# A change to a kernel

A Trainium2 kernel in raw Bass. Each change is traced through the code before it is run; then its result is given, and at the end why.

## The kernel

This version passes the check below. Parts that the changes do not touch are left out, as marked.

~~~python
from contextlib import ExitStack
import concourse.bass as bass
from concourse import mybir
F32 = mybir.dt.float32
F32R = mybir.dt.float32r
F16 = mybir.dt.float16
I32 = mybir.dt.int32
ALU = mybir.AluOpType
ACT = mybir.ActivationFunctionType
AX = mybir.AxisListType
P = 128
EPS = 1e-5
TOP_K = 2
HALVES = 2
STATIC_TILES = HALVES
FAR = 1000
def gated_block(nc, x, ctx_rows, ctx_cols, g_xattn, g_ffn, w_gate, b_gate, w_e, b_e, out):
    B, Q, D = x.shape
    KV = ctx_rows.shape[1]
    E = w_gate.shape[2]
    H = w_e.shape[2]
    KD = D // P
    HB = H // 2
    N_TOK = B * Q
    HALF_B = B // HALVES
# ... lines 26 to 40 stand in the diff
            return es.enter_context(nc.semaphore(name))
        def sb(name, shape, dt=F32):
            return es.enter_context(nc.sbuf_tensor(name, shape, dt))
        hn_rows = nc.dram_tensor("hn_rows", [N_TOK, D], F32, kind="Internal").ap()
# ... lines 45 to 48 left out
        ident = sb("ident", [P, P])
        before = sb("before", [Q, Q], F16)
        ones = sb("ones", [Q, Q], F16)
        iota_slot = sb("iota_slot", [Q, P], F16)
        iota_col = sb("iota_col", [Q, COLS], F16)
        expert_base = [sb(f"expert_base{h}", [Q, E]) for h in range(HALVES)]
        expert_no = sb("expert_no", [Q, TOP_K, E])
        tok_far = sb("tok_far", [Q, B])
        own_row = sb("own_row", [P, 1])
# ... lines 58 to 63 stand in the diff
        wg = sb("wg", [P, KD, E])
        bg = sb("bg", [P, E])
        gx = sb("gx", [P, 1])
        gf = sb("gf", [P, 1])
        tgx = sb("tgx", [P, 1])
# ... lines 69 to 80 stand in the diff
        neg_half = sb("neg_half", [Q, 2])
        guess = sb("guess", [Q, 2])
        guess_sq = sb("guess_sq", [Q, 2])
# ... lines 84 to 94 left out
        chosen_sum = [sb(f"chosen_sum{h}", [Q, E], F16) for h in range(HALVES)]
        skip = sb("skip", [Q, E])
# ... lines 97 to 99 left out
        slot_i = sb("slot_i", [Q, TOP_K], I32)
        slot_col_i = sb("slot_col_i", [Q, TOP_K], I32)
        slot_row_i = sb("slot_row_i", [Q, TOP_K], I32)
# ... lines 103 to 105 left out
        tok_col = sb("tok_col", [Q, TOP_K, COLS], F16)
        over_sum = sb("over_sum", [1, E])
        over_f = sb("over_f", [1, E])
        over_i = sb("over_i", [1, E], I32)
# ... lines 110 to 112 left out
        wh = [sb("wh0", [P, KD, H], F32R), None]
        stack, (raw0,) = region([("raw0", [P, KD, H], F32)])
        stack.close()
        wl = [sb("wl0", [P, KD, H], F32R), None]
        xg = [sb(f"xg{t}", [P, D]) for t in range(2)]
        xh = [sb(f"xh{t}", [P, KD, P], F32R) for t in range(2)]
        xl = [sb(f"xl{t}", [P, KD, P], F32R) for t in range(2)]
        hn = sb("hn", [Q, D])
# ... lines 121 to 124 left out
        stack2, (ctx0, ctx1, probsT, qn, _) = region([
            ("ctx0", [P, len(KV_T), D], F32), ("ctx1", [P, len(KV_T), D], F32), ("probsT", [P, len(KV_T), Q], F32),
            ("qn", [Q, D], F32), ("gap1", [P, (32768 - 2 * len(KV_T) * D * 4 - len(KV_T) * Q * 4 - D * 4 - 32) // 4], F32)])
        stack3, (x_all,) = region([("x_all", [Q, B, D], F32)])
# ... lines 129 to 131 left out
        stack, (raw1,) = region([("raw1", [P, KD, H], F32)])
        stack.close()
        wl[1] = sb("wl1", [P, KD, H], F32R)
# ... lines 135 to 143 stand in the diff
        ps = [es.enter_context(nc.psum_tensor(f"ps{j}", [P, 2 * 512], F32)) for j in range(4)]
        att_ps = ps[0][0:Q, 0:D]
        hT_ps = [ps[1][:, 0:512], ps[1][:, 512:1024]]
        logit_ps = ps[1][0:Q, 512 + 400:512 + 400 + E]
        qT_ps = [ps[2][:, 0:512], ps[1][:, 0:512]]
        score_ps = ps[2][0:Q, 512:512 + KV]
        slot_ps = ps[3][:, 0:COLS]
# ... lines 151 to 157 stand in the diff
            return ps[(2, 0)[n]] if n < 2 else ps[3 if n % 2 == 0 else 2]
        s_const0 = sem("const_filled")
        s_const = sem("const_ready")
# ... lines 161 to 191 left out
        s_rank_read = sem("ranks_read")
        s_sum = sem("chosen_summed")
        s_count = sem("counts_ready")
# ... lines 195 to 200 stand in the diff
        s_zero = sem("spare_rows_zeroed")
        s_wh = sem("w_high_ready")
        s_wl = sem("w_low_ready")
        s_wfree = sem("w_used")
        s_gath = [sem(f"gathered{t}") for t in range(2)]
# ... lines 206 to 211 left out
        s_half_row = sem("half_rows_named")
        s_last = sem("last_halves_multiplied")
        s_added = [sem(f"y_added{t}") for t in range(2)]
# ... lines 215 to 222 stand in the diff
        o_added = sem("over_y_added")
        def wait_apart(eng, semaphore, value):
            if not isinstance(value, int):
                value = eng.to_reg(value)
            eng.wait_ge(s_const, 1)
            eng.wait_ge(semaphore, value)
        def overs(eng, e):
            return (eng.value_load(tile_table[0:1, 0, e:e + 1], min_val=0, max_val=OVER),
                    eng.value_load(tile_table[0:1, 1, e:e + 1], min_val=0, max_val=OVER * E))
# ... lines 232 to 244 left out
        def _(sp):
            def load_x(b):
                sp.dma_start(x_all[:, b, :], x[b, :, :]).then_inc(s_x[b - 1], 16)
            def load_keys(b):
                for h in range(2):
                    ks = slice(h * KD // 2, (h + 1) * KD // 2)
# ... lines 251 to 253 left out
            def load_bias(e):
                sp.dma_start(bias[e % 2][:, :], b_e[e, :].partition_broadcast(P)).then_inc(s_bias[e % 2], 16)
# ... lines 256 to 287 left out
        def _(pe):
            def turn_queries(b):
# ... lines 290 to 292 left out
                for g in range(2):
                    for j in range(4):
                        mm = nc.tensor.transpose(qT_ps[g][:, j * Q:(j + 1) * Q],
                                                 qn[:, (4 * g + j) * P:(4 * g + j + 1) * P], ident[0:Q, 0:Q])
                    mm.then_inc(s_qT, 1)
            def scores(b):
                pe.wait_ge(s_qTe, 2 * b + 2)
                for k in range(KD):
                    if k % (KD // 2) == 0:
                        pe.wait_ge(s_kT[b % 2][k // (KD // 2)], 16 * (b // 2 + 1))
                    mm = nc.tensor.matmul(score_ps, qT[:, k, :], kT[b % 2][:, k, :], start=(k == 0), stop=(k == KD - 1))
                mm.then_inc(s_scores, 1)
            def turn_probs(b):
# ... lines 306 to 308 left out
                for a, (first, rows) in enumerate(KV_T):
                    mm = nc.tensor.transpose(probsT_ps[0:rows, a * Q:(a + 1) * Q], probs[:, first:first + rows],
                                             ident[0:Q, 0:Q])
                mm.then_inc(s_pT, 1)
            ATT = 2 * len(KV_T)
            def attend(b, first=0, end=ATT):
                if first == 0:
# ... lines 316 to 318 left out
                for i in range(first, end):
# ... lines 320 to 322 left out
                    rows = KV_T[a][1]
                    mm = nc.tensor.matmul(att_ps[:, n * 512:(n + 1) * 512], probsT[0:rows, a, :],
                                          ctx_t[b % 2][0:rows, a, n * 512:(n + 1) * 512],
                                          start=(a == 0), stop=(a == LAST))
                if end == ATT:
                    mm.then_inc(s_att, 1)
            def turn_hidden(b):
# ... lines 330 to 332 left out
                for g in range(2):
                    for j in range(4):
                        mm = nc.tensor.transpose(hT_ps[g][:, j * Q:(j + 1) * Q],
                                                 hn[:, (4 * g + j) * P:(4 * g + j + 1) * P], ident[0:Q, 0:Q])
                    mm.then_inc(s_hT, 1)
            def logits(b):
# ... lines 339 to 341 left out
                for k in range(KD):
                    mm = nc.tensor.matmul(logit_ps, hnT[:, k, :], wg[:, k, :], start=(k == 0), stop=(k == KD - 1))
                mm.then_inc(s_logit_ps, 1)
            def ranks(b):
                first = b % HALF_B == 0
                pe.wait_ge(s_chosen, b + 1)
                pe.wait_ge(s_pTe, min(b + 3, B))
                mm = nc.tensor.matmul(rank_ps, before[:, :], chosen[:, :], start=True, stop=first)
                if not first:
                    pe.wait_ge(s_sum, b)
                    mm = nc.tensor.matmul(rank_ps, ones[:, :], chosen_sum[b // HALF_B][:, :], start=False, stop=True)
                mm.then_inc(s_rank, 1)
            def counts(half):
                pe.wait_ge(s_sum, HALF_B * (half + 1))
                nc.tensor.matmul(count_ps, ones[:, :], chosen_sum[half][:, :], start=True, stop=True
                                 ).then_inc(s_count, 1)
# ... lines 358 to 364 stand in the diff
                mm.then_inc(s_slots, 1)
            def turn_rows(into, rows):
                for k in range(KD):
                    mm = nc.tensor.transpose(into[:, k * P:(k + 1) * P], rows[:, k * P:(k + 1) * P], ident[:, :])
                return mm
            def turn_tile(n):
                pe.wait_ge(s_gath[n % 2], 16 * (n // 2 + 1))
# ... lines 372 to 375 left out
                turn_rows(xT_ps(n), xg[n % 2]).then_inc(s_xT, 1)
            HH, HL, LH = 0, 1, 2
            def multiply(high, low, p, k, into, products, first, last, parts=(0, 1)):
                for c in products:
                    rows, weights = ((high, wh[p]), (high, wl[p]), (low, wh[p]))[c]
                    for n in parts:
                        mm = nc.tensor.matmul(into[:, n * HB:(n + 1) * HB], rows[:, k, :],
                                              weights[:, k, n * HB:(n + 1) * HB],
                                              start=(k == 0 and c == first), stop=(k == KD - 1 and c == last))
                return mm
# ... lines 386 to 399 stand in the diff
                    wait_apart(pe, s_xl, PLACE[e, 1] + 1)
                    turn_over(over_before, 0)
            def overflow(e, over, over_before):
                with pe.If(over > 0):
                    multiply_over(e, over_before, 0)
                    with pe.If(over > 1):
                        with pe.Fori(1, OVER) as j:
                            with pe.If(over > j):
# ... lines 408 to 436 left out
            for k in range(KD):
                pe.wait_ge(s_wl, k + 1)
                tile(0, k, (HH, HL), None)
# ... lines 440 to 451 left out
            for k in range(KD):
                mm = tile(0, k, (LH,), LH)
# ... lines 454 to 457 left out
            mm.then_inc(s_mm, 1)
            pe.wait_ge(s_xl, 2)
            for k in range(KD):
                pe.wait_ge(s_wh, KD + k + 1)
                tile(1, k, (HH, LH), None)
# ... lines 463 to 465 left out
            for k in range(KD):
                pe.wait_ge(s_wl, KD + k + 1)
                mm = tile(1, k, (HL,), HL)
                if k == 3:
                    turn_tile(2)
                if k == 4:
                    pe.wait_ge(s_table, 1)
                    over, over_before = overs(pe, 0)
                    first_over(0, over, over_before)
            mm.then_inc(s_mm, 1)
            for n in range(2, N_TILES):
                e, half = ORDER[n]
                if half == 1:
                    overflow(e, over, over_before)
                if n + 1 < N_TILES and ORDER[n + 1][1] == 1:
                    over, over_before = overs(pe, ORDER[n + 1][0])
# ... lines 482 to 486 left out
                if n + 1 == N_TILES:
                    for part in range(2):
                        for k in range(KD):
                            mm = multiply(xh[n % 2], xl[n % 2], e % 2, k, y_ps(n), (HH, HL, LH), HH, LH, (part,))
                        mm.then_inc(s_last, 1)
                    break
                for k in range(KD):
                    if half == 0:
                        pe.wait_ge(s_wl, KD * e + k + 1)
                    mm = tile(n, k)
                    if half == 1:
                        mm.then_inc(s_wfree, 1)
                    if n + 1 < N_TILES:
                        if k == 2:
                            turn_tile(n + 1)
                        if k == 5 and ORDER[n + 1][1] == 1:
                            first_over(ORDER[n + 1][0], over, over_before)
                if half == 0:
                    mm.then_inc(s_mm, 1)
        @block.scalar
        def _(act):
            def normalise(dst, b, column_no, done):
                nc.scalar.activation(dst[:, :], x_all[:, b, :], ACT.Identity, bias=shift[:, column_no:column_no + 1],
# ... lines 510 to 521 left out
            def evacuate_turned(b, turned, banks, dst, done):
                for g in range(2):
                    act.wait_ge(turned, 2 * b + g + 1)
                    nc.scalar.activation(dst[:, 4 * g:4 * g + 4, :].rearrange("p k q -> p (k q)"),
                                         banks[g][:, 0:4 * Q], ACT.Copy).then_inc(done, 1)
            def evacuate_probs(b):
                act.wait_ge(s_pT, b + 1)
                rows = KV_T[LAST][1]
                nc.scalar.activation(probsT[:, 0:LAST, :].rearrange("p a q -> p (a q)"), probsT_ps[:, 0:LAST * Q],
                                     ACT.Copy)
                nc.scalar.activation(probsT[0:rows, LAST, :], probsT_ps[0:rows, LAST * Q:(LAST + 1) * Q], ACT.Copy
                                     ).then_inc(s_pTe, 1)
            def exponentials(b):
# ... lines 535 to 538 left out
                nc.scalar.activation(probs[:, :], score_ps, ACT.Exp, bias=neg_max[:, :], accum_out=prob_sum[:, :]
                                     ).then_inc(s_probs, 1)
            def split_weights(e, k):
                act.wait_ge(s_raw[e % 2][k], 16 * (e // 2 + 1))
                nc.scalar.activation(wh[e % 2][:, k, :], raw[e % 2][:, k, :], ACT.Copy).then_inc(s_wh, 1)
            def split_rows(high, turned):
                return nc.scalar.activation(high[:, :, :].rearrange("p k m -> p (k m)"), turned[:, :], ACT.Copy)
            def split_tile(n):
# ... lines 547 to 549 left out
                split_rows(xh[n % 2], xT_ps(n)).then_inc(s_xh, 1)
            def wait_multiplied(eng, n):
                e, half = ORDER[n]
                if half == 0:
# ... lines 554 to 562 stand in the diff
                             ).then_inc(s_ctx[b % 2][0], 16)
                act.dma_start(ctx_t[b % 2][0:rows, LAST, :], ctx_rows[b, first:KV, :]).then_inc(s_ctx[b % 2][1], 16)
            normalise_query(0)
# ... lines 566 to 573 left out
            nc.scalar.mul(tgf_half[:, :], tgf[:, :], 1.0 / TOP_K).then_inc(s_tgf, 1)
# ... lines 575 to 599 left out
            for k in range(KD):
                split_weights(1, k)
            split_tile(2)
# ... lines 603 to 609 stand in the diff
                    with act.If(over > 1):
# ... lines 611 to 617 stand in the diff
                    split_weights(w, k)
                if n + 1 < N_TILES:
                    split_tile(n + 1)
# ... lines 621 to 627 stand in the diff
        def _(dve):
            steps = [0]
            def link(ins):
                steps[0] += 1
                ins.then_inc(s_dve, 1)
                dve.wait_ge(s_dve, steps[0])
# ... lines 634 to 636 left out
            def measure_query(b):
                if b > 0:
                    dve.wait_ge(s_x[b - 1], 16)
                for h in range(2):
                    if b == 0:
                        dve.wait_ge(s_x0[h], 16)
                    last = measure(b, 1, h)
                return last
            def norm(call, last, first_col, end_col):
                cols = slice(first_col, end_col)
                link(last)
                for c in range(first_col, end_col):
                    last = nc.vector.bn_aggr(mean_var[:, c, :], stats[:, c, :, :])
                link(last)
                nc.vector.tensor_scalar(var_eps[:, cols], mean_var[:, cols, 1], EPS, None, ALU.add).then_inc(s_var, 1)
                dve.wait_ge(s_var, call + 1)
                link(nc.vector.tensor_scalar(neg_half[:, cols], var_eps[:, cols], -0.5, None, ALU.mult))
                dve.wait_ge(s_root, call + 1)
                link(nc.vector.tensor_tensor(guess_sq[:, cols], guess[:, cols], guess[:, cols], ALU.mult))
                link(nc.vector.tensor_tensor(guess_sq[:, cols], guess_sq[:, cols], neg_half[:, cols], ALU.mult))
# ... lines 657 to 660 left out
                link(nc.vector.scalar_tensor_tensor(out=inv_std[:, cols], in0=guess_sq[:, cols], scalar=1.5,
                                                    in1=guess[:, cols], op0=ALU.add, op1=ALU.mult))
                nc.vector.scalar_tensor_tensor(out=shift[:, cols], in0=mean_var[:, cols, 0], scalar=-1.0,
                                               in1=inv_std[:, cols], op0=ALU.mult, op1=ALU.mult).then_inc(s_xn, 1)
# ... lines 665 to 669 left out
            def coefficient(b):
# ... lines 671 to 673 left out
                link(nc.vector.reciprocal(inv_sum[:, :], prob_sum[:, :]))
                nc.vector.tensor_tensor(coef[:, :], inv_sum[:, :], tgx[0:Q, :], ALU.mult).then_inc(s_coef, 1)
            def add_attention(b):
                dve.wait_ge(s_coef, b + 1)
                dve.wait_ge(s_att, b + 1)
                rows = x_all[:, b, :]
                nc.vector.scalar_tensor_tensor(out=rows, in0=att_ps, scalar=coef[:, 0:1], in1=rows,
                                               op0=ALU.mult, op1=ALU.add).then_inc(s_h, 1)
# ... lines 682 to 685 left out
            def choose(b):
                dve.wait_ge(s_logit_ps, b + 1)
                nc.vector.tensor_tensor(logit[:, :], logit_ps, bg[0:Q, :], ALU.add).then_inc(s_logit, 1)
                dve.wait_ge(s_logit, b + 1)
                link(nc.vector.max(out=top[:, :], in_=logit[:, :]))
                link(nc.vector.max_index(out=top_no[:, :], in_max=top[:, :], in_values=logit[:, :]))
                link(nc.vector.tensor_tensor(onehot[:, :, :], top_no[:, 0:TOP_K].unsqueeze(2).to_broadcast([Q, TOP_K, E]),
                                             expert_no[:, :, :], ALU.is_equal))
                nc.vector.tensor_tensor(chosen[:, :], onehot[:, 0, :], onehot[:, 1, :], ALU.add).then_inc(s_chosen, 1)
            def locate(b):
                half = b // HALF_B
                dve.wait_ge(s_rank, b + 1)
                if half == 1:
                    nc.vector.scalar_tensor_tensor(out=slot_skip[:, :], in0=rank_ps, scalar=float(P), in1=skip[:, :],
                                                   op0=ALU.is_ge, op1=ALU.mult)
                nc.vector.tensor_tensor(slot_of[:, :], rank_ps, expert_base[half][:, :], ALU.add
                                        ).then_inc(s_rank_read, 1)
                dve.wait_ge(s_rank_read, b + 1)
                if half == 1:
                    link(nc.vector.tensor_tensor(slot_of[:, :], slot_of[:, :], slot_skip[:, :], ALU.add))
                link(nc.vector.tensor_tensor(picked[:, :, :], slot_of[:, :].unsqueeze(1).to_broadcast([Q, TOP_K, E]),
# ... lines 707 to 714 stand in the diff
                    dve.wait_ge(s_slots, b)
                for c in range(TOP_K):
                    nc.vector.tensor_scalar(at_row[:, c, :], iota_slot[:, :], slot_row[:, c:c + 1], None, ALU.is_equal)
                    last = nc.vector.tensor_scalar(tok_col[:, c, :], iota_col[:, :], slot_col[:, c:c + 1],
                                                   tok_far[:, b:b + 1], ALU.is_equal, ALU.mult)
                last.then_inc(s_tok_col, 1)
                if b % HALF_B == 0:
                    nc.vector.tensor_copy(chosen_sum[half][:, :], chosen[:, :]).then_inc(s_sum, 1)
                else:
                    dve.wait_ge(s_sum, b)
                    nc.vector.tensor_tensor(chosen_sum[half][:, :], chosen_sum[half][:, :], chosen[:, :], ALU.add
# ... lines 726 to 756 stand in the diff
                link(nc.vector.tensor_reduce(over_b[:, :], over_m[:, :, :], AX.X, ALU.add))
                nc.vector.tensor_copy(tile_table[:, 1, :], over_b[:, :]).then_inc(s_table, 1)
            def split_weights(e, k):
                dve.wait_ge(s_wh, KD * e + k + 1)
                nc.vector.tensor_tensor(wl[e % 2][:, k, :], raw[e % 2][:, k, :], wh[e % 2][:, k, :], ALU.subtract
                                        ).then_inc(s_wl, 1)
            def split_rows(low, high, turned):
                return nc.vector.tensor_tensor(low[:, :, :].rearrange("p k m -> p (k m)"), turned[:, :],
                                               high[:, :, :].rearrange("p k m -> p (k m)"), ALU.subtract)
            def split_tile(n):
                dve.wait_ge(s_xh, n + 1)
                split_rows(xl[n % 2], xh[n % 2], xT_ps(n)).then_inc(s_xl, 1)
            def finish(banks, e, dst, evacuated, n, ready):
                nc.vector.tensor_tensor(dst[:, :], banks[:, :], bias[e % 2][:, :], ALU.add).then_inc(evacuated, 1)
                dve.wait_ge(evacuated, n)
                nc.vector.tensor_scalar(dst[:, :], dst[:, :], 0.0, tgf_half[:, 0:1], ALU.max, ALU.mult
                                        ).then_inc(ready, 1)
            def evacuate(n):
                e, half = ORDER[n]
                if half == 0:
                    dve.wait_ge(s_mm, [t for t in ORDER if t[1] == 0].index((e, 0)) + 1)
                else:
                    dve.wait_ge(s_wfree, KD * (e + 1))
                dve.wait_ge(s_bias[e % 2], 16 * (e // 2 + 1))
# ... lines 781 to 795 stand in the diff
                    name_tokens(0)
                if s >= 3:
                    choose(s - 3)
# ... lines 799 to 807 left out
                if s + 2 < B:
                    last = measure_query(s + 2)
                if s >= 1:
                    add_attention(s - 1)
                    last = measure_hidden(s - 1)
                norm(s + 2, last, 0 if s >= 1 else 1, 2 if s + 2 < B else 1)
# ... lines 814 to 824 left out
            split_tile(1)
            locate(B - 1)
            name_tokens(1)
# ... lines 828 to 833 stand in the diff
            dve.wait_ge(s_hn, B)
# ... lines 835 to 842 stand in the diff
                e, half = ORDER[n]
                if n > 2:
                    evacuate(n - 1)
                if half == 1:
                    with dve.If(over > 0):
                        evacuate_over(e, over_before, 0)
# ... lines 849 to 855 stand in the diff
                w, early, late = chunks(n)
                for k in early:
                    split_weights(w, k)
                if n + 1 < N_TILES:
# ... lines 860 to 867 stand in the diff
            dve.wait_ge(s_added[n % 2], 16 * (n // 2))
            for part in range(2):
                cols = slice(part * HB, (part + 1) * HB)
                dve.wait_ge(s_last, part + 1)
                nc.vector.tensor_tensor(y[n % 2][:, cols], y_ps(n)[:, cols], bias[(E - 1) % 2][:, cols], ALU.add
                                        ).then_inc(s_yev, 1)
                dve.wait_ge(s_yev, N_TILES + part)
                nc.vector.tensor_scalar(y[n % 2][:, cols], y[n % 2][:, cols], 0.0, tgf_half[:, 0:1], ALU.max, ALU.mult
                                        ).then_inc(s_y, 1)
        @block.gpsimd
        def _(pool):
            made = [0]
            g = nc.gpsimd
            def link(ins):
                made[0] += 1
                ins.then_inc(s_const0, 1)
            def count_up(t, pattern, base, channel):
                link(g.iota(t, pattern, base=base, channel_multiplier=channel, allow_small_or_imprecise_dtypes=True))
            link(g.memset(ident[:, :], 0.0))
            link(g.memset(before[:, :], 1.0))
            link(g.memset(lower_e[:, :, :], 1.0))
            link(g.memset(minus_half[:, :], -0.5))
            pool.wait_ge(s_const0, made[0])
            link(g.affine_select(out=ident[:, :], in_=ident[:, :], compare_op=ALU.not_equal, fill=1.0, base=0,
                                 pattern=[[-1, P]], channel_multiplier=1))
            link(g.affine_select(out=before[:, :], in_=before[:, :], compare_op=ALU.is_gt, fill=0.0, base=0,
                                 pattern=[[1, Q]], channel_multiplier=-1))
            link(g.affine_select(out=lower_e[:, :, :], in_=lower_e[:, :, :], compare_op=ALU.is_gt, fill=0.0, base=0,
                                 pattern=[[1, E], [-1, E]], channel_multiplier=0))
# ... lines 897 to 908 stand in the diff
            pool.wait_ge(s_const0, made[0])
            pool.nop().then_inc(s_const, 1)
# ... lines 911 to 913 left out
            def store_normed(b):
                pool.wait_ge(s_hn, b + 1)
                g.dma_start(hn_rows[b * Q:(b + 1) * Q, :], hn[:, :]).then_inc(s_hnstore, 16)
            def gather(dst, idx, done, rows=hn_rows):
                g.indirect_dma_start(dst[:, :], None, rows, bass.IndirectOffsetOnAxis(idx, 0)).then_inc(done, 16)
# ... lines 919 to 927 stand in the diff
            def wait_added(n):
                for t in range(max(0, n - 1), n + 1):
                    pool.wait_ge(s_added[t % 2], 16 * (t // 2 + 1))
            def add_tile(n):
                pool.wait_ge(s_y, n + 1)
                if n == 1:
                    wait_added(0)
                if n == 3:
# ... lines 936 to 949 stand in the diff
            def add_overs(e, over, over_before):
# ... lines 951 to 957 stand in the diff
                        wait_apart(pool, s_added[t % 2], 16 * (t // 2 + 1))
                    add_over(0)
                    with pool.If(over > 1):
                        with pool.Fori(1, OVER) as j:
                            with pool.If(over > j):
# ... lines 963 to 966 left out
            def guess_root(call, first_col, end_col):
                cols = slice(first_col, end_col)
# ... lines 969 to 976 left out
            for s in range(1, B + 1):
                if s == HALF_B + 3:
                    pool.wait_ge(s_tokens, 1)
# ... lines 980 to 985 left out
                if s == 2:
                    for t in range(HALVES):
                        rows = out[N_TOK + t * P:N_TOK + (t + 1) * P, :].rearrange("p (a d) -> p a d", d=256)
                        g.dma_start(rows, zero[:, :].unsqueeze(1).to_broadcast([P, D // 256, 256])).then_inc(s_zero, 16)
            pool.wait_ge(s_zero, 32)
            pool.wait_ge(s_hstore, 16 * B)
            pool.wait_ge(s_hnstore, 16 * B)
# ... lines 993 to 1001 stand in the diff
            gather_first_over(0, over, over_before)
            add_tile(0)
            gather_tile(4)
            add_tile(1)
            for n in range(2, N_TILES):
                e, half = ORDER[n]
                if half == 1:
                    add_overs(e, over, over_before)
                    if e + 1 < E:
                        over, over_before = overs(pool, e + 1)
                        gather_first_over(e + 1, over, over_before)
                if n + 3 < N_TILES:
                    gather_tile(n + 3)
                if n + 1 < N_TILES:
                    add_tile(n)
            wait_added(N_TILES - 3)
            n = N_TILES - 1
            half_rows = out.rearrange("n (a d) -> (n a) d", a=2)
            pool.wait_ge(s_half_row, 2)
            for part in range(2):
                cols = slice(part * HB, (part + 1) * HB)
                pool.wait_ge(s_y, N_TILES + part)
                g.indirect_dma_start(half_rows, bass.IndirectOffsetOnAxis(half_row[:, part:part + 1], 0),
                                     y[n % 2][:, cols], None, compute_op=ALU.add).then_inc(s_added[n % 2], 16)
            pool.wait_ge(s_added[(n - 1) % 2], 16 * ((n - 1) // 2 + 1))
            pool.wait_ge(s_added[n % 2], 16 * (n // 2 + 2))
# ... lines 1028 to 1051 left out
~~~

## The check

Each version is built for the chip and then run in the instruction-level simulator with its race detector on. The run must end, and the outputs must be finite and agree with the reference within bounds. A version can fail by a data race, a semaphore race, a deadlock, NaN or inf, wrong values, a read of memory that it has not written, or a refusal by the build. The simulator fills memory that was never written with NaN and refuses most reads of bytes that still belong to an earlier tile.

## Change 1, to the kernel above

~~~diff
--- before.py
+++ after.py
@@ -26,15 +26,16 @@
     KV_T = [(a, min(P, KV - a)) for a in range(0, KV, P)]
     LAST = len(KV_T) - 1
     HALF_TOK = HALF_B * Q
-    OVER = -(-HALVES * (HALF_TOK - P) // P)
-    TILES_E = STATIC_TILES + OVER
-    COLS = E * TILES_E
+    UNIT = 32
+    GROUPS = P // UNIT
+    HQ = H // GROUPS
+    OVER = -(-HALVES * (HALF_TOK - P) // UNIT)
+    UNITS_E = STATIC_TILES * GROUPS + OVER
+    COLS = E * UNITS_E
     N_TILES = STATIC_TILES * E
     assert out.shape[0] == N_TOK + 2 * P and H == D and E == KD == B and N_TOK < FAR
     ORDER = [(0, 0), (1, 0), (0, 1), (1, 1)] + [(e, h) for e in range(2, E) for h in range(HALVES)]
     PLACE = {t: n for n, t in enumerate(ORDER)}
-    def column(e, half):
-        return e * TILES_E + half * (TILES_E - 1)
     es = ExitStack()
     with es:
         def sem(name):
@@ -58,6 +59,9 @@
         own_shift = sb("own_shift", [P, 1])
         spare_row = [sb(f"spare_row{h}", [P, 1]) for h in range(HALVES)]
         spare_shift = [sb(f"spare_shift{h}", [P, 1]) for h in range(HALVES)]
+        row_i = sb("row_i", [P, 1], I32)
+        quarter_i = sb("quarter_i", [P, 1], I32)
+        quarter_no = sb("quarter_no", [P, 1])
         minus_half = sb("minus_half", [Q, 2])
         lower_e = sb("lower_e", [Q, E, E])
         zero = sb("zero", [P, 256])
@@ -69,12 +73,16 @@
         tgf = sb("tgf", [P, 1])
         tgf_half = sb("tgf_half", [P, 1])
         tile_table = sb("tile_table", [1, 2, E], I32)
-        src_token = sb("src_token", [P, COLS], I32)
-        dst_token = sb("dst_token", [P, COLS], I32)
+        src_token = sb("src_token", [P, HALVES, E], I32)
+        dst_token = sb("dst_token", [P, HALVES, E], I32)
+        src_over = sb("src_over", [P, E, OVER], I32)
+        dst_over = sb("dst_over", [P, E, OVER], I32)
         half_row = sb("half_row", [P, 2], I32)
         idx_over = sb("idx_over", [P, 2], I32)
-        slot_acc = sb("slot_acc", [P, COLS])
-        is_used = sb("is_used", [P, COLS])
+        slot_acc = sb("slot_acc", [P, E])
+        is_used = sb("is_used", [P, E])
+        over_acc = sb("over_acc", [P, E, OVER])
+        over_used = sb("over_used", [P, E, OVER])
         stats = sb("stats", [Q, 2, 2, 6])
         mean_var = sb("mean_var", [Q, 2, 2])
         var_eps = sb("var_eps", [Q, 2])
@@ -135,9 +143,9 @@
         wh[1] = sb("wh1", [P, KD, H], F32R)
         y = [sb(f"y{t}", [P, H]) for t in range(2)]
         bias = [sb(f"bias{t}", [P, H]) for t in range(2)]
-        over_rows = sb("over_rows", [P, D])
-        xh_over = sb("xh_over", [P, KD, P], F32R)
-        xl_over = sb("xl_over", [P, KD, P], F32R)
+        over_rows = sb("over_rows", [UNIT, D])
+        x_over = sb("x_over", [P, KD, UNIT])
+        over_y = sb("over_y", [P, HQ])
         raw = [raw0, raw1]
         kT = [kT0, kT1]
         ctx_t = [ctx0, ctx1]
@@ -151,7 +159,7 @@
         probsT_ps = ps[3][:, 512:512 + len(KV_T) * Q]
         rank_ps = ps[3][0:Q, 512 + 304:512 + 304 + E]
         count_ps = ps[3][0:Q, 512 + 320:512 + 320 + E]
-        over_ps = ps[0]
+        over_ps = ps[0][:, 0:HQ]
         def xT_ps(n):
             return ps[(2, 0)[n]] if n < 2 else ps[1]
         def y_ps(n):
@@ -195,6 +203,7 @@
         s_tok_col = sem("tok_col_ready")
         s_slots = sem("slots_ready")
         s_tokens = sem("tokens_ready")
+        s_over_read = sem("first_overs_read")
         s_table = sem("tile_table_ready")
         s_hstore = sem("h_stored")
         s_hnstore = sem("hn_stored")
@@ -215,8 +224,7 @@
         o_idx = sem("over_idx_staged")
         o_gath = sem("over_gathered")
         o_xT = sem("over_x_turned")
-        o_xh = sem("over_x_high_ready")
-        o_xl = sem("over_x_low_ready")
+        o_x = sem("over_x_ready")
         o_mm = sem("over_multiplied")
         o_yev = sem("over_y_evacuated")
         o_y = sem("over_y_ready")
@@ -358,7 +366,7 @@
             def slots(b):
                 pe.wait_ge(s_tok_col, b + 1)
                 if b == HALF_B:
-                    pe.wait_ge(s_tokens, 1)
+                    pe.wait_ge(s_over_read, 1)
                 for c in range(TOP_K):
                     mm = nc.tensor.matmul(slot_ps, at_row[:, c, :], tok_col[:, c, :], start=(b % HALF_B == 0 and c == 0),
                                           stop=(b % HALF_B == HALF_B - 1 and c == TOP_K - 1))
@@ -386,14 +394,21 @@
             def tile(n, k, products=(HH, HL, LH), last=LH):
                 return multiply(xh[n % 2], xl[n % 2], ORDER[n][0] % 2, k, y_ps(n), products, HH, last)
             def turn_over(over_before, j):
-                pe.wait_ge(o_gath, 16 * (over_before + j) + 16)
-                turn_rows(ps[1], over_rows).then_inc(o_xT, 1)
+                wait_apart(pe, o_gath, 16 * (over_before + j) + 16)
+                for k in range(KD):
+                    mm = nc.tensor.transpose(ps[1][:, k * UNIT:(k + 1) * UNIT], over_rows[:, k * P:(k + 1) * P],
+                                             ident[0:UNIT, 0:UNIT])
+                mm.then_inc(o_xT, 1)
             def multiply_over(e, over_before, j):
                 n = over_before + j
-                pe.wait_ge(o_xl, n + 1)
+                pe.wait_ge(o_x, n + 1)
                 pe.wait_ge(o_yev, n + 1)
                 for k in range(KD):
-                    mm = multiply(xh_over, xl_over, e % 2, k, over_ps, (HH, HL, LH), HH, LH)
+                    for w in (wh[e % 2], wl[e % 2]):
+                        for c in range(GROUPS):
+                            mm = nc.tensor.matmul(over_ps[c * UNIT:(c + 1) * UNIT, :], x_over[:, k, :],
+                                                  w[:, k, c * HQ:(c + 1) * HQ].bitcast(F32),
+                                                  start=(k == 0 and w is wh[e % 2]), stop=(k == KD - 1 and w is wl[e % 2]))
                 mm.then_inc(o_mm, 1)
             def first_over(e, over, over_before):
                 with pe.If(over > 0):
@@ -554,9 +569,10 @@
                     eng.wait_ge(s_mm, [t for t in ORDER if t[1] == 0].index((e, 0)) + 1)
                 else:
                     eng.wait_ge(s_wfree, KD * (e + 1))
-            def split_over(over_before, j):
+            def copy_over(over_before, j):
                 act.wait_ge(o_xT, over_before + j + 1)
-                split_rows(xh_over, ps[1]).then_inc(o_xh, 1)
+                nc.scalar.activation(x_over[:, :, :].rearrange("p k m -> p (k m)"), ps[1][:, 0:KD * UNIT], ACT.Copy
+                                     ).then_inc(o_x, 1)
             def load_values(b):
                 first, rows = KV_T[LAST]
                 act.dma_start(ctx_t[b % 2][:, 0:LAST, :], ctx_rows[b, 0:first, :].rearrange("(a p) d -> p a d", p=P)
@@ -603,7 +619,7 @@
             act.wait_ge(s_table, 1)
             over, over_before = overs(act, 0)
             with act.If(over > 0):
-                split_over(over_before, 0)
+                copy_over(over_before, 0)
             for n in range(2, N_TILES):
                 e, half = ORDER[n]
                 if half == 1:
@@ -611,7 +627,7 @@
                         with act.Fori(1, OVER) as j:
                             with act.If(over > j):
                                 act.wait_ge(o_mm, over_before + j)
-                                split_over(over_before, j)
+                                copy_over(over_before, j)
                         act.nop()
                 w, early, late = chunks(n)
                 for k in early:
@@ -621,7 +637,7 @@
                     if ORDER[n + 1][1] == 1:
                         over, over_before = overs(act, ORDER[n + 1][0])
                         with act.If(over > 0):
-                            split_over(over_before, 0)
+                            copy_over(over_before, 0)
                 for k in late:
                     split_weights(w, k)
         @block.vector
@@ -707,8 +723,8 @@
                                              onehot[:, :, :], ALU.mult))
                 with nc.allow_low_precision(reason="whole numbers below 2**13"):
                     link(nc.vector.tensor_reduce(slot_i[:, :], picked[:, :, :], AX.X, ALU.add))
-                nc.vector.tensor_scalar(slot_col_i[:, :], slot_i[:, :], 7, None, ALU.logical_shift_right)
-                link(nc.vector.tensor_scalar(slot_row_i[:, :], slot_i[:, :], P - 1, None, ALU.bitwise_and))
+                nc.vector.tensor_scalar(slot_col_i[:, :], slot_i[:, :], 5, None, ALU.logical_shift_right)
+                link(nc.vector.tensor_scalar(slot_row_i[:, :], slot_i[:, :], UNIT - 1, None, ALU.bitwise_and))
                 nc.vector.tensor_copy(slot_col[:, :], slot_col_i[:, :])
                 link(nc.vector.tensor_copy(slot_row[:, :], slot_row_i[:, :]))
                 if b > 0:
@@ -726,31 +742,48 @@
                                             ).then_inc(s_sum, 1)
             def name_tokens(half):
                 dve.wait_ge(s_slots, HALF_B * (half + 1))
-                acc = slot_acc
+                units = slot_ps.rearrange("p (e u) -> p e u", e=E)
+                first = half * (UNITS_E - GROUPS)
+                for c in range(GROUPS):
+                    rows = slice(c * UNIT, (c + 1) * UNIT)
+                    last = nc.vector.tensor_copy(slot_acc[rows, :], units[rows, :, first + c])
+                link(last)
+                link(nc.vector.tensor_scalar(is_used[:, :], slot_acc[:, :], 0.0, own_shift[:, 0:1], ALU.is_lt, ALU.mult))
+                link(nc.vector.scalar_tensor_tensor(out=src_token[:, half, :], in0=slot_acc[:, :], scalar=own_row[:, 0:1],
+                                                    in1=is_used[:, :], op0=ALU.add, op1=ALU.add))
+                link(nc.vector.tensor_scalar(is_used[:, :], slot_acc[:, :], 0.0, spare_shift[half][:, 0:1], ALU.is_lt,
+                                             ALU.mult))
+                nc.vector.scalar_tensor_tensor(out=dst_token[:, half, :], in0=slot_acc[:, :],
+                                               scalar=spare_row[half][:, 0:1], in1=is_used[:, :], op0=ALU.add, op1=ALU.add
+                                               ).then_inc(s_tokens, 1)
+                units = units[:, :, GROUPS:GROUPS + OVER]
                 if half == 0:
-                    link(nc.vector.tensor_copy(acc[:, :], slot_ps))
+                    nc.vector.tensor_copy(over_acc[:, :, :], units).then_inc(s_over_read, 1)
                 else:
-                    link(nc.vector.tensor_tensor(acc[:, :], acc[:, :], slot_ps, ALU.add))
-                def some(t):
-                    t = t[:, :].rearrange("p (e t) -> p e t", e=E)
-                    return t[:, :, 0:1] if half == 0 else t[:, :, 1:TILES_E]
-                link(nc.vector.tensor_scalar(some(is_used), some(acc), 0.0, own_shift[:, 0:1], ALU.is_lt, ALU.mult))
-                link(nc.vector.scalar_tensor_tensor(out=some(src_token), in0=some(acc), scalar=own_row[:, 0:1],
-                                                    in1=some(is_used), op0=ALU.add, op1=ALU.add))
-                link(nc.vector.tensor_scalar(some(is_used), some(acc), 0.0, spare_shift[half][:, 0:1], ALU.is_lt,
+                    dve.wait_ge(s_over_read, 1)
+                    link(nc.vector.tensor_tensor(over_acc[:, :, :], over_acc[:, :, :], units, ALU.add))
+            def name_overs():
+                link(nc.vector.tensor_scalar(over_used[:, :, :], over_acc[:, :, :], 0.0, own_shift[:, 0:1], ALU.is_lt,
                                              ALU.mult))
-                nc.vector.scalar_tensor_tensor(out=some(dst_token), in0=some(acc), scalar=spare_row[half][:, 0:1],
-                                               in1=some(is_used), op0=ALU.add, op1=ALU.add).then_inc(s_tokens, 1)
+                link(nc.vector.scalar_tensor_tensor(out=src_over[:, :, :], in0=over_acc[:, :, :], scalar=own_row[:, 0:1],
+                                                    in1=over_used[:, :, :], op0=ALU.add, op1=ALU.add))
+                link(nc.vector.tensor_scalar(over_used[:, :, :], over_acc[:, :, :], 0.0, spare_shift[0][:, 0:1], ALU.is_lt,
+                                             ALU.mult))
+                link(nc.vector.scalar_tensor_tensor(out=over_used[:, :, :], in0=over_acc[:, :, :],
+                                                    scalar=spare_row[0][:, 0:1], in1=over_used[:, :, :],
+                                                    op0=ALU.add, op1=ALU.add))
+                link(nc.vector.tensor_scalar(dst_over[:, :, :], over_used[:, :, :], float(GROUPS), quarter_no[:, 0:1],
+                                             ALU.mult, ALU.add))
             def count_first_half():
                 dve.wait_ge(s_count, 1)
-                link(nc.vector.tensor_scalar(skip[:, :], count_ps, float(P), float(-TILES_E * P), ALU.max, ALU.add))
+                link(nc.vector.tensor_scalar(skip[:, :], count_ps, float(P), float(-UNITS_E * UNIT), ALU.max, ALU.add))
             def fill_table():
                 dve.wait_ge(s_count, 2)
                 link(nc.vector.tensor_scalar(over_sum[:, :], count_ps[0:1, :], float(P), None, ALU.max))
-                link(nc.vector.scalar_tensor_tensor(out=over_f[:, :], in0=over_sum[:, :], scalar=float((TILES_E - 1) * P - 1),
+                link(nc.vector.scalar_tensor_tensor(out=over_f[:, :], in0=over_sum[:, :], scalar=float(UNITS_E * UNIT - HALVES * P + UNIT - 1),
                                                     in1=skip[0:1, :], op0=ALU.add, op1=ALU.add))
                 link(nc.vector.tensor_copy(over_i[:, :], over_f[:, :]))
-                link(nc.vector.tensor_scalar(tile_table[:, 0, :], over_i[:, :], 7, None, ALU.logical_shift_right))
+                link(nc.vector.tensor_scalar(tile_table[:, 0, :], over_i[:, :], 5, None, ALU.logical_shift_right))
                 link(nc.vector.tensor_copy(over_e[:, :], tile_table[:, 0, :]))
                 link(nc.vector.tensor_tensor(over_m[:, :, :], lower_e[0:1, :, :],
                                              over_e[:, :].unsqueeze(1).to_broadcast([1, E, E]), ALU.mult))
@@ -781,15 +814,21 @@
                 if n >= 2:
                     dve.wait_ge(s_added[n % 2], 16 * (n // 2))
                 finish(y_ps(n), e, y[n % 2], s_yev, n + 1, s_y)
-            def split_over(over_before, j):
-                dve.wait_ge(o_xh, over_before + j + 1)
-                split_rows(xl_over, xh_over, ps[1]).then_inc(o_xl, 1)
             def evacuate_over(e, over_before, j):
                 n = over_before + j
                 dve.wait_ge(o_mm, n + 1)
-                finish(over_ps, e, over_rows, o_yev, n + 2, o_y)
+                for c in range(GROUPS):
+                    rows = slice(c * UNIT, (c + 1) * UNIT)
+                    last = nc.vector.tensor_tensor(over_y[rows, :], over_ps[rows, :],
+                                                   bias[e % 2][rows, c * HQ:(c + 1) * HQ], ALU.add)
+                last.then_inc(o_yev, 1)
+                dve.wait_ge(o_yev, n + 2)
+                nc.vector.tensor_scalar(over_y[:, :], over_y[:, :], 0.0, tgf_half[:, 0:1], ALU.max, ALU.mult
+                                        ).then_inc(o_y, 1)
             norm(0, measure_query(0), 1, 2)
             dve.wait_ge(s_const, 1)
+            link(nc.vector.tensor_scalar(quarter_i[:, :], row_i[:, :], 5, None, ALU.logical_shift_right))
+            link(nc.vector.tensor_copy(quarter_no[:, :], quarter_i[:, :]))
             norm(1, measure_query(1), 1, 2)
             for s in range(B):
                 if s == HALF_B + 3:
@@ -828,6 +867,7 @@
             for k in range(KD):
                 split_weights(1, k)
                 if k == KD // 2:
+                    name_overs()
                     fill_table()
             split_tile(2)
             dve.wait_ge(s_hstore, 16 * B)
@@ -835,8 +875,6 @@
             dve.wait_ge(s_tgf, 1)
             evacuate(0)
             over, over_before = overs(dve, 0)
-            with dve.If(over > 0):
-                split_over(over_before, 0)
             evacuate(1)
             dve.nop().then_inc(o_yev, 1)
             for n in range(2, N_TILES):
@@ -849,7 +887,6 @@
                         with dve.If(over > 1):
                             with dve.Fori(1, OVER) as j:
                                 with dve.If(over > j):
-                                    split_over(over_before, j)
                                     evacuate_over(e, over_before, j)
                             dve.nop()
                         dve.nop()
@@ -860,8 +897,6 @@
                     split_tile(n + 1)
                     if ORDER[n + 1][1] == 1:
                         over, over_before = overs(dve, ORDER[n + 1][0])
-                        with dve.If(over > 0):
-                            split_over(over_before, 0)
                 for k in late:
                     split_weights(w, k)
             n = N_TILES - 1
@@ -897,12 +932,13 @@
             link(g.memset(ones[:, :], 1.0))
             link(g.memset(zero[:, :], 0.0))
             count_up(expert_no[:, :, :], [[0, TOP_K], [1, E]], 0, 0)
-            count_up(iota_slot[:, :], [[1, P]], 0, 0)
+            count_up(iota_slot[:, :], [[0, GROUPS], [1, UNIT]], 0, 0)
             count_up(iota_col[:, :], [[1, COLS]], 0, 0)
             for h in range(HALVES):
-                count_up(expert_base[h][:, :], [[TILES_E * P, E]], h * (TILES_E - 1) * P, 0)
+                count_up(expert_base[h][:, :], [[UNITS_E * UNIT, E]], h * (UNITS_E - GROUPS) * UNIT, 0)
                 count_up(spare_row[h][:, :], [[0, 1]], N_TOK + h * P, 1)
                 count_up(spare_shift[h][:, :], [[0, 1]], FAR - N_TOK - h * P, -1)
+            count_up(row_i[:, :], [[0, 1]], 0, 1)
             count_up(own_row[:, :], [[0, 1]], 0, 1)
             count_up(own_shift[:, :], [[0, 1]], FAR, -1)
             count_up(tok_far[:, :], [[Q, B]], -FAR, 1)
@@ -919,9 +955,8 @@
             def gather_tile(n):
                 if n >= 2:
                     pool.wait_ge(s_xT, n - 1)
-                col = column(*ORDER[n])
-                half = ORDER[n][1]
-                gather(xg[n % 2], src_token[:, col:col + 1], s_gath[n % 2], hn_rows[0:HALF_TOK * (half + 1), :])
+                e, half = ORDER[n]
+                gather(xg[n % 2], src_token[:, half, e:e + 1], s_gath[n % 2], hn_rows[0:HALF_TOK * (half + 1), :])
             def add_rows(rows, idx, added):
                 g.indirect_dma_start(out, bass.IndirectOffsetOnAxis(idx, 0), rows[:, :], None,
                                      compute_op=ALU.add).then_inc(added, 16)
@@ -936,14 +971,14 @@
                     wait_added(2)
                 if n >= 4:
                     wait_added(n - 2)
-                col = column(*ORDER[n])
-                add_rows(y[n % 2], dst_token[:, col:col + 1], s_added[n % 2])
+                e, half = ORDER[n]
+                add_rows(y[n % 2], dst_token[:, half, e:e + 1], s_added[n % 2])
             def gather_over(e, over_before, j):
-                col = bass.ds(e * TILES_E + 1 + j, 1)
-                g.tensor_copy(idx_over[:, 0:1], src_token[:, col])
-                g.tensor_copy(idx_over[:, 1:2], dst_token[:, col]).then_inc(o_idx, 1)
+                col = bass.ds(e * OVER + j, 1)
+                g.tensor_copy(idx_over[:, 0:1], src_over[:, :, :].rearrange("p e u -> p (e u)")[:, col])
+                g.tensor_copy(idx_over[:, 1:2], dst_over[:, :, :].rearrange("p e u -> p (e u)")[:, col]).then_inc(o_idx, 1)
                 wait_apart(pool, o_idx, over_before + j + 1)
-                gather(over_rows, idx_over[:, 0:1], o_gath)
+                gather(over_rows, idx_over[0:UNIT, 0:1], o_gath)
             def gather_first_over(e, over, over_before):
                 with pool.If(over > 0):
                     gather_over(e, over_before, 0)
@@ -951,7 +986,9 @@
                 def add_over(j):
                     n = over_before + j
                     wait_apart(pool, o_y, n + 1)
-                    add_rows(over_rows, idx_over[:, 1:2], o_added)
+                    quarters = out.rearrange("n (a d) -> (n a) d", a=GROUPS)
+                    g.indirect_dma_start(quarters, bass.IndirectOffsetOnAxis(idx_over[:, 1:2], 0), over_y[:, :], None,
+                                         compute_op=ALU.add).then_inc(o_added, 16)
                     wait_apart(pool, o_added, 16 * n + 16)
                 with pool.If(over > 0):
                     for t in range(PLACE[e, 1] - 2, PLACE[e, 1]):
@@ -993,9 +1030,8 @@
             pool.wait_ge(s_tokens, 2)
             gather_tile(2)
             gather_tile(3)
-            col = column(*ORDER[N_TILES - 1])
             for part in range(2):
-                g.tensor_scalar(half_row[:, part:part + 1], dst_token[:, col:col + 1], 2.0, float(part), ALU.mult, ALU.add
+                g.tensor_scalar(half_row[:, part:part + 1], dst_token[:, HALVES - 1, E - 1:E], 2.0, float(part), ALU.mult, ALU.add
                                 ).then_inc(s_half_row, 1)
             pool.wait_ge(s_table, 1)
             over, over_before = overs(pool, 0)
~~~

### Trace

1. Hunks in order.
 - Constants: UNIT=32, GROUPS=4, HQ=H/4; OVER, UNITS_E and COLS are counted in 32-row units; `column` is gone.
 - New `row_i`, `quarter_i`, `quarter_no`; `src_token`/`dst_token` become [P, HALVES, E]; new `src_over`, `dst_over`, `over_acc`, `over_used`.
 - `over_rows` shrinks to 32 partitions; `x_over` (1 KiB per partition) and `over_y` replace `xh_over`/`xl_over`.
 - `over_ps` becomes the first HQ columns of `ps[0]`; semaphore `s_over_read` is added and `o_x` replaces `o_xh`/`o_xl`.
 - PE: `slots` wait, `turn_over`, `multiply_over`. ACT: `copy_over`.
 - DVE: `locate` shift and mask, `name_tokens`, `name_overs`, skip and table, `evacuate_over`; `split_over` removed.
 - Pool: iotas, gather columns, quarter-row add.

2. Shapes. `E == KD == B` and `D == H`; the eight-way turn `4 * g + j` gives KD=8, so D=1024 and HQ=256. Q is not printed; take Q=64 as an example: HALF_TOK=256, OVER=ceil(256/32)=8, UNITS_E=16, COLS=128. `slot_ps` uses 128 of 512 columns, one bank. Slots end at 8*16*32=4096, below the 2**13 named in the code. SBUF shrinks: 8 KiB leave, about 2 KiB plus a few small tables arrive.

3. Does the slot map hold? `iota_slot` with [[0,4],[1,32]] is m mod 32, so `at_row` marks the same row in all four partition groups and every `slot_ps` unit column is replicated four times. Half 0, rank 0..127 falls in units 0..3. `slot_acc[rows, :]` takes `units[rows, :, first + c]`, group c from unit c, so partition 32c+r holds slot 32c+r. Half 1 has base (16-4)*32=384 and first=12: consistent. Values are -1000+token, exact in F16.

4. Overflow slots. `skip` is max(c0,128)-512. A half 1 rank of 130 gets 384+130+max(c0,128)-512 = max(c0,128)+2, following the half 0 overflow. The first overflow unit is 4, matching `units[:, :, GROUPS:GROUPS + OVER]`. The table computes max(c1,128)+(512-256+31)+max(c0,128)-512, which is the excess plus 31; shifted by 5 that is a ceiling. At most 2*(256-128)=256 rows occur, eight units.

5. Is `slot_ps` overwritten while still read? For half 0, `slots(HALF_B)` now waits for `s_over_read`, raised by the copy into `over_acc` after the four copies have been linked. In half 1 the `over_acc` addition runs after `s_tokens` reaches 2, so Pool may gather tile 2 early. The PE writes the bank of `slot_ps` next for y tile 2. Before that, tile 1 executes `pe.wait_ge(s_wl, KD + k + 1)`, and DVE raises those counts in `split_weights(1, k)`, behind `name_tokens(1)` and its final `link`. That closes it.

6. Scratch reuse. `is_used` is rewritten only after the source instruction is linked. `over_acc` is read in half 1 after `dve.wait_ge(s_over_read, 1)`. The [:, 0, :] token tables read by early gathers are disjoint from the [:, 1, :] writes.

7. Who writes `src_over` and `dst_over` before Pool reads? `name_overs()` precedes `fill_table()` on DVE, each instruction linked; Pool has `pool.wait_ge(s_table, 1)` before `overs`. `row_i` is filled before `s_const`, and DVE waits for `s_const` before shifting it; `quarter_no` is linked.

8. Index values. A used source is token, an unused one is p. `dst_over` is 4*(token or N_TOK+p)+p//32. The view `n (a d) -> (n a) d` has 256-wide rows, and partition 32c+r carries quarter c of row r. The largest row is 4*(N_TOK+127)+3, inside the N_TOK+256 rows. Tokens of one expert are unique and spare rows are distinct, so no destination index repeats in one DMA.

9. Transposes: [32,128] in, identity 32x32, out [128,32] at columns 32k; the eight fill 256 columns of one bank. `copy_over` reads exactly `KD * UNIT` = 256 columns. The next `turn_tile` writes `ps[1]` only after `overflow`, whose `pe.wait_ge(o_x, n + 1)` proves that read done. The earlier tile's readers are covered by `wait_apart(pe, s_xl, PLACE[e, 1] + 1)`.

10. Matmul operands: x [128,32] F32 and weights [128,256] viewed as F32, the same element size, so both sides have one dtype. The output is 32 partitions at 0, 32, 64, 96. The Trainium skill gives those four starts as legal column tiles.

11. Written bits: at k=0 four starts hit one bank, c=0..3, then `wl` accumulates. Would the start for c=1 wipe c=0? The Trainium skill states that a first matmul clears a bank only over the 32-partition quadrants it writes, and groups in different quadrants of one bank are independent. Each c keeps its own quadrant. The last instruction, k=7 with `wl`, c=3, raises `o_mm`; matmuls complete in program order. The sum x*(wh+wl) keeps x in full, so nothing is lost against the three-product form.

12. Counts with over=3, before=0. The DVE nop sets `o_yev`=1. Multiply 0 waits for 1; evacuation 0 raises it once, on the fourth quarter, to 2, and waits for 2. Multiply 1 waits for 2, and the last, n=2, waits for 3. `o_x` waits are 1, 2, 3. ACT before copy 1 waits for `o_mm` 1, so `x_over` is free. The next expert's first copy waits for `o_xT`, issued on PE behind the former multiplications.

13. Is `over_y` overwritten under its DMA? Evacuation n follows `o_mm`, then `o_x`, `o_xT`, and `o_gath` of n; Pool starts gather n after `wait_apart(pool, o_added, 16 * n + 16)` for n-1. The same chain protects `idx_over`; `over_rows` is transposed before `o_y`. The printed excerpt omits Pool's loop body, so j>0 rests partly on unshown lines.

14. Engine legality in `evacuate_over`: one PSUM input, one SBUF bias starting in the output's quadrant; no pair of SBUF inputs differs in quadrant. The four quarters are read by the full-width `tensor_scalar` after the `o_yev` wait. Removing DVE's `split_over` takes away only `o_xh` waits and `o_xl` increments; no printed line still uses either name.

15. Remaining: `half_row` reads `dst_token[:, 1, 7:8]`, the last tile's column; Pool waited for `s_tokens` 2. `bass.ds` on the flattened [P, E*OVER] view stays within e*OVER+OVER-1.

16. No fault follows from the printed lines. The riskiest new access is the late half 1 read of `slot_ps`, closed by the `s_wl` wait in tile 1; next are the quadrant starts in one bank. The residual risk is a builder refusal of the two-dimension iota pattern or the column tiles in fp32. The forecast is a pass.

Verdict before the run: it passes the check (chance of passing: 77 in 100).

### Result

The version passed the check. It also gave the right result on a Trainium2 chip.

## Why change 1 passed

A near version failed with a data race:

~~~text
RaceCondition: Serialization hazard (Pool instruction with Q7 core 2 writing SBUF partitions 32-47 then Pool instruction with Q7 core 0 writing SBUF partitions 32-47): the earlier instruction is Pool instruction #23 and engine Pool is only synchronized with Pool instructions through #8 when the current instruction issues; two Q7 cores both reading, or both writing, the same 16 SBUF partitions at the same time can corrupt data and hang the Pool engine (seen on trn2 hardware). Make the Pool engine wait for the earlier instruction's completion before it issues the current one.
Earlier instruction:
[cut]
~~~

From that version to this one:

~~~diff
--- before.py
+++ after.py
@@ -60,4 +60,6 @@
         spare_row = [sb(f"spare_row{h}", [P, 1]) for h in range(HALVES)]
         spare_shift = [sb(f"spare_shift{h}", [P, 1]) for h in range(HALVES)]
+        row_i = sb("row_i", [P, 1], I32)
+        quarter_i = sb("quarter_i", [P, 1], I32)
         quarter_no = sb("quarter_no", [P, 1])
         minus_half = sb("minus_half", [Q, 2])
@@ -826,4 +828,6 @@
             norm(0, measure_query(0), 1, 2)
             dve.wait_ge(s_const, 1)
+            link(nc.vector.tensor_scalar(quarter_i[:, :], row_i[:, :], 5, None, ALU.logical_shift_right))
+            link(nc.vector.tensor_copy(quarter_no[:, :], quarter_i[:, :]))
             norm(1, measure_query(1), 1, 2)
             for s in range(B):
@@ -935,6 +939,5 @@
                 count_up(spare_row[h][:, :], [[0, 1]], N_TOK + h * P, 1)
                 count_up(spare_shift[h][:, :], [[0, 1]], FAR - N_TOK - h * P, -1)
-            for c in range(GROUPS):
-                link(g.memset(quarter_no[c * UNIT:(c + 1) * UNIT, :], float(c)))
+            count_up(row_i[:, :], [[0, 1]], 0, 1)
             count_up(own_row[:, :], [[0, 1]], 0, 1)
             count_up(own_shift[:, :], [[0, 1]], FAR, -1)
~~~

The place most easily broken is the construction of `quarter_no`, which holds p//32. The near version filled it with Pool memsets on `quarter_no[c * UNIT:(c + 1) * UNIT, :]`.

The rule, a settled fact, is that Q7 cores are counted from the operand's start partition. From partition 0, core 2 serves partitions 32-47. From partition 32, core 0 serves them. The message reports exactly that pair of cores. The later instruction is therefore likely the memset with c = 1, and the earlier one, #23, likely a preceding iota over all partitions from 0. Its text is cut, so the name stays likely.

The Trainium skill's GPSIMD page adds that consecutive Pool instructions are no barrier between cores. `link` in the Pool block only increments `s_const0`; one wait on `made[0]` follows the first four memsets and the next comes only after the whole run, and the message says synchronization reached only #8.

The passing version keeps one owner per partition with `count_up(row_i[:, :], [[0, 1]], 0, 1)`, which starts at partition 0. The division moves to the Vector engine: `ALU.logical_shift_right` by 5, then a copy into `quarter_no`, behind `dve.wait_ge(s_const, 1)` and inside `link`. The other quarter-sliced compute accesses in the changed lines run on the Vector or Tensor engine, so this Pool hazard does not reach them.

The trace in hindsight. The forecast was right. Step 7 came nearest to the decisive place: it closed the order from `row_i` through `s_const` to `quarter_no`. It did not ask which Q7 core writes which partitions, so the danger shown by the near version was not examined. Steps 5, 11 and 12 closed other real risks: the late `slot_ps` read, four starts in one bank, and the `o_yev` counts. The pass settles step 16's doubt about a builder refusal of the two-dimension iota and the fp32 column tiles. Step 2 used Q=64 as an example, and step 13 rested partly on Pool's unshown loop body. The near version on a chip: not run.

To carry over. When a change adds a Pool compute instruction on a partition slice that does not start at 0, check which Q7 core owns those partitions in the neighbouring Pool instructions and whether a completed wait separates them.
